# A change to a kernel

A Trainium2 kernel in raw Bass. Each change is traced through the code before it is run; then its result is given, and at the end why.

## The inputs

From the reference program:

~~~python
kernel_name = 'mk_prb_d1_jaxref_r8_77c25b'
~~~

The reference program's inputs, by name, type and shape:

~~~text
L0_attn_source: float32 [32, 256, 128]
L0_attn_Wq: float32 [16, 128, 64]
L0_attn_bq: float32 [16, 64]
L0_attn_Wk: float32 [16, 128, 64]
L0_attn_bk: float32 [16, 64]
L0_attn_Wv: float32 [16, 128, 64]
L0_attn_bv: float32 [16, 64]
L0_attn_Wc: float32 [1024, 128]
L0_attn_bc: float32 [128]
L0_ffn_gate_w: float32 [8, 128]
L0_ffn_gate_b: float32 [8]
L0_ffn_w1: float32 [8, 256, 128]
L0_ffn_b1: float32 [8, 256]
L0_ffn_w3: float32 [8, 256, 128]
L0_ffn_b3: float32 [8, 256]
L0_ffn_w2: float32 [8, 128, 128]
L0_ffn_b2: float32 [8, 128]
L0_ffn_sw1: float32 [256, 128]
L0_ffn_sb1: float32 [256]
L0_ffn_sw3: float32 [256, 128]
L0_ffn_sb3: float32 [256]
L0_ffn_sw2: float32 [128, 128]
L0_ffn_sb2: float32 [128]
~~~

## The kernel

This version passes the check below. Parts that the changes do not touch are left out, as marked.

~~~python
from contextlib import ExitStack
import numpy as np
import concourse.bass as bass
from concourse import mybir
ALU = mybir.AluOpType
ACT = mybir.ActivationFunctionType
AX = mybir.AxisListType
F32 = mybir.dt.float32
F32R = mybir.dt.float32r
I32 = mybir.dt.int32
U32 = mybir.dt.uint32
P = 128
H, DK = 16, 64
PAIRS = H // 2
STEPS = PAIRS
E = 8
NE = E + 1
LIMIT = 7.0
ALPHA = 1.702
EPS = 1e-5
MASKED = -1e30
GROUP = 4
HALVES = 2
FIRST_R, END_R = 6, 30
R_PER_SEQ = STEPS - 2
def is_int(v):
    return isinstance(v, int)
def units_before(b):
    if is_int(b) and b <= FIRST_R:
        return 2 * b
    if is_int(b) and b > END_R:
        return 2 * FIRST_R + STEPS * (END_R - FIRST_R) + 2 * (b - END_R)
    return STEPS * b - (STEPS - 2) * FIRST_R
def adds_before(b):
    if is_int(b):
        if b <= FIRST_R:
            return max(b - 1, 0)
        n = FIRST_R - 1 + 1 + 3
        if b <= END_R:
            return n + 7 * (b - FIRST_R - 1)
        n += 7 * (END_R - FIRST_R - 1) + 4
        return n + (b - END_R - 1)
    return 7 * b + (FIRST_R + 3 - 7 * (FIRST_R + 1))
def add_index_of_seq(b):
    late = 3 if not is_int(b) or FIRST_R <= b < END_R else 0
    return adds_before(b + 1) + late
def add_index_of_tile(b, j):
    if j >= 3:
        return adds_before(b + 1) + j - 3
    late = 0 if is_int(b) and b == FIRST_R else 3
    return adds_before(b) + late + 1 + j
# ... lines 52 to 56 left out
        there = not is_int(b) or 0 <= b < end
        self.shared = there and s < 2
        self.routed = there and s >= 2 and routing
        self.there = self.shared or self.routed
        self.tt, self.j, self.b = s, s - 2, b
# ... lines 62 to 66 left out
def build(nc, source, Wq, bq, Wk, bk, Wv, bv, Wc, bc, gate_w, gate_b, w1, b1, w3, b3, w2, b2,
          sw1, sb1, sw3, sb3, sw2, sb2, out):
    B, L, D = source.shape
    assert D == P and L == 2 * P
    KT = L // P
    TILES = B * KT
    TOKENS = TILES * P
    GROUPS = TILES // GROUP
    HT = TILES // HALVES
    RT = 2 * HT + E
    assert RT * HALVES == R_PER_SEQ * (END_R - FIRST_R)
    SCALE = float(DK) ** -0.5
    QCOLS = [L - P * kt for kt in range(KT)]
    QOFF = [sum(QCOLS[:kt]) for kt in range(KT)]
    SW = sum(QCOLS)
    HALF_SEQS = B // HALVES
    SMALL, CONSTS = 6, 7
    RT_CHOSEN, RT_STEPS = 25, 52
    x_rows = source.rearrange("b l d -> (b l) d")
    out_rows = out.rearrange("b l d -> (b l) d")
    xnT_dram = nc.dram_tensor("xnT_dram", (B, P, 2 * L), F32).ap()
    xn_dram = nc.dram_tensor("xn_dram", (TOKENS + P, P), F32).ap()
    sum_dram = nc.dram_tensor("sum_dram", (TOKENS + P, P), F32).ap()
    slots_dram = [nc.dram_tensor(f"slots_dram{h}", (P * RT, 2), I32).ap() for h in range(HALVES)]
    ctx = ExitStack()
    with ctx:
        def sb(name, shape, dt=F32):
            return ctx.enter_context(nc.sbuf_tensor(name, shape, dt))
        def ps(name):
            return ctx.enter_context(nc.psum_tensor(name, [P, 512], F32))
        def sem(name):
            return ctx.enter_context(nc.semaphore(name))
        ident = sb("ident", [P, P])
# ... lines 100 to 102 left out
        before = sb("before", [P, P], F32R)
# ... lines 104 to 144 left out
        pairs = sb("pairs", [P, HALVES, 2, HT, 2], I32)
        slot_row = sb("slot_row", [P, HALVES, 2, HT], U32)
        tile_e = sb("tile_e", [P, RT])
        tile_expert = sb("tile_expert", [P, HALVES * RT], I32)
        slots = sb("slots", [P, HALVES * RT, 2], I32)
# ... lines 150 to 160 left out
        xu = sb("xu", [P, 2, P])
        xuT = [sb(f"xuT{part}", [P, 2, P], F32R) for part in range(2)]
# ... lines 163 to 171 left out
        p_qk, p_v, p_s0, p_s1, p_o, p_acc, p_h, p_t = [ps(n) for n in
            ("p_qk", "p_v", "p_s0", "p_s1", "p_o", "p_acc", "p_h", "p_t")]
# ... lines 174 to 192 left out
        slots_init = sem("slots_init")
# ... lines 194 to 207 left out
        rt = sem("rt")
        gate_sub = sem("gate_sub")
        gate_exp = sem("gate_exp")
        counted = sem("counted")
        scattered = sem("scattered")
        slots_in = sem("slots_in")
        xT_in = [sem(f"xT_in{i}") for i in range(2)]
        qk_proj = sem("qk_proj")
        qk_ready = sem("qk_ready")
# ... lines 217 to 220 left out
        v_proj = sem("v_proj")
        v_scaled = sem("v_scaled")
        av_done = sem("av_done")
        heads_ready = sem("heads_ready")
# ... lines 225 to 229 left out
        xuT_done = sem("xuT_done")
        xuT_hi = sem("xuT_hi")
        xuT_lo = sem("xuT_lo")
# ... lines 233 to 241 left out
        aT_ready = sem("aT_ready")
        yu_done = sem("yu_done")
        yu_ready = sem("yu_ready")
        out_stored = sem("out_stored")
        waits_apart = sem("waits_apart")
        def apart(eng):
            eng.sem_inc(waits_apart, 1)
        def unit(b, s):
            return Unit(b, s, B)
        def group_at(b, s, late):
            if not is_int(b):
                return None
            k = STEPS * b + s - late
            g = k // 2 + 1
            return g if k >= 0 and k % 2 == 0 and g < GROUPS else None
        def half_at(b, s, late):
            if not is_int(b):
                return None
            for h in range(HALVES):
                if STEPS * b + s == 2 * (GROUPS // HALVES * (h + 1) - 2) + 3 + late:
                    return h
            return None
        def w13_raw(e):
            return raw[:, 2 + e % 2, 0:4 * P].rearrange("p (w u d) -> p w u d", w=2, u=2)
        def w2_raw():
            return raw[:, 0:2, :].rearrange("p a b -> p (a b)")[:, 0:NE * P].rearrange("p (e f) -> p e f", e=NE)
# ... lines 268 to 270 left out
        def main_loop(eng, sequence):
            for i in range(FIRST_R // 2 + 1):
                for par in range(2):
                    sequence(i, par)
            with eng.Fori(FIRST_R // 2 + 1, END_R // 2) as i:
                for par in range(2):
                    sequence(i, par)
            for i in range(END_R // 2, B // 2):
                for par in range(2):
                    sequence(i, par)
        @block.sync
        def _(sp):
# ... lines 283 to 297 left out
            def load_x(g):
                sp.dma_start(xg[:, g % 2], x_rows[g * GROUP * P:(g + 1) * GROUP * P].rearrange("(t p) d -> p t d", p=P)).then_inc(xg_in[g % 2], 16)
# ... lines 300 to 325 left out
            def store_xn(g):
                sp.wait_ge(xn_done, g + 1)
                sp.dma_start(xn_dram[g * GROUP * P:(g + 1) * GROUP * P].rearrange("(t p) d -> p t d", p=P), xg[:, g % 2]).then_inc(xn_stored[g % 2], 16)
            def store_xnT(g):
                sp.wait_ge(xnT_lo, g + 1)
                for part in range(2):
                    n = GROUP // KT
                    dst = xnT_dram[g * n:(g + 1) * n].rearrange("s p (a l) -> p s a l", a=2)[:, :, part]
                    sp.dma_start(dst, xnT[part][:, g % 2].bitcast(F32).rearrange("p (s l) -> p s l", l=L)).then_inc(xnT_stored[g % 2], 16)
            def load_seq(b, par):
                sp.dma_start(xT[par][:, :, :].bitcast(F32).rearrange("p a l -> p (a l)"),
                             xnT_dram[bass.ds(b, 1)].rearrange("s p n -> (s p) n")).then_inc(xT_in[par], 16)
            def copy_out(lo, hi):
                def rows(t):
                    return t[lo:hi].rearrange("(a r) d -> a (r d)", a=P)
                sp.dma_start(rows(out_rows), rows(sum_dram)).then_inc(out_stored, 16)
            store_xn(0)
            store_xnT(0)
            sp.wait_ge(xnT_stored[0], 32)
            load_seq(0, 0)
# ... lines 346 to 349 left out
            for b in range(FIRST_R):
                for s in range(STEPS):
# ... lines 352 to 358 left out
                    g = group_at(b, s, 1)
                    if g is not None:
                        store_xnT(g)
                    h = half_at(b, s, 6)
                    if h is not None:
                        sp.wait_ge(scattered, 16 * 2 * HT * (h + 1))
                        sp.dma_start(slots[:, h * RT:(h + 1) * RT, :].rearrange("p j c -> p (j c)"),
                                     slots_dram[h].rearrange("(p j) c -> p (j c)", p=P)).then_inc(slots_in, 16)
                sp.wait_ge(qk_proj, PAIRS * (b + 1))
                g = (b + 2) // (GROUP // KT)
                sp.wait_ge(xnT_stored[g % 2], 32 * (g // 2 + 1))
                load_seq(b + 2, b % 2)
            def reload(i0, i1):
                with sp.Fori(i0, i1) as i:
                    for par in range(2):
                        sp.wait_ge(qk_proj, PAIRS * (2 * i + par + 1))
                        apart(sp)
                        load_seq(2 * i + par + 2, par)
            last = RT - 1
# ... lines 378 to 389 left out
        def _(pool):
            for t in (b13, bvr, b2r):
                pool.memset(t[:, :].bitcast(F32), 0.0).then_inc(zeroed, 1)
            pool.memset(ident[:, :], 0.0).then_inc(zeroed, 1)
            pool.memset(mask[:, :], 0.0).then_inc(zeroed, 1)
            pool.memset(before_f[:, :], 1.0).then_inc(zeroed, 1)
# ... lines 396 to 400 left out
            pool.affine_select(out=before_f[:, :], in_=before_f[:, :], compare_op=ALU.is_ge, fill=0.0,
                               base=-1, pattern=[[1, P]], channel_multiplier=-1).then_inc(consts, 1)
            pool.iota(token_no[:, :], [[P, TILES]], base=0, channel_multiplier=1).then_inc(consts, 1)
            pool.iota(tile_no[:, :], [[1, RT]], base=0, channel_multiplier=0,
                      allow_small_or_imprecise_dtypes=True).then_inc(consts, 1)
            empty = raw[:, 2, 0:2 * RT].bitcast(I32).rearrange("p (j c) -> p j c", c=2)
            pool.wait_ge(wT_done, NE)
            pool.iota(empty[:, :, 0], [[0, RT]], base=TOKENS, channel_multiplier=1).then_inc(consts, 1)
            pool.memset(empty[:, :, 1], 0).then_inc(consts, 1)
            pool.wait_ge(consts, CONSTS)
            for h in range(HALVES):
                pool.dma_start(slots_dram[h].rearrange("(p j) c -> p (j c)", p=P), empty.rearrange("p j c -> p (j c)")).then_inc(slots_init, 16)
            def scatter_slots(h):
                pool.wait_ge(slots_init, 16 * HALVES)
                pool.wait_ge(rt, RT_STEPS * (h + 1))
                for c in range(2):
                    for t in range(HT):
                        pool.indirect_dma_start(
                            out=slots_dram[h][:, :], out_offset=bass.IndirectOffsetOnAxis(ap=slot_row[:, h, c, t:t + 1], axis=0),
                            in_=pairs[:, h, c, t, :], in_offset=None).then_inc(scattered, 16)
            def gather(u):
                if is_int(u.r) and u.r in (0, RT):
                    pool.wait_ge(slots_in, 16 * (u.r // RT + 1))
                if not is_int(u.r) and u.j == 0:
                    pool.wait_ge(slots_in, 16 * HALVES)
                if not is_int(u.r) or u.r >= R_PER_SEQ:
                    pool.wait_ge(added, 16 * (add_index_of_tile(u.b - 1, u.j) + 1))
                pool.tensor_copy(slot[:, u.j, :], slots[:, bass.ds(u.r, 1), :].rearrange("p a c -> p (a c)")).then_inc(slot_ready, 1)
                if not is_int(u.r) or u.r >= 2:
                    pool.wait_ge(xuT_done, u.r - 1)
                    apart(pool)
                pool.wait_ge(slot_ready, u.r + 1)
                apart(pool)
                pool.indirect_dma_start(out=xu[:, u.j % 2, :], out_offset=None, in_=xn_dram[:, :],
                                        in_offset=bass.IndirectOffsetOnAxis(ap=slot[:, u.j, 0:1].bitcast(U32), axis=0)).then_inc(xu_in[u.j % 2], 16)
            def before_add(n):
                if is_int(n) and n == 0:
                    pool.wait_ge(sum_init, 16 * 6)
                else:
                    pool.wait_ge(added, 16 * n)
                    apart(pool)
            def add_tile(u):
                pool.wait_ge(yu_ready, u.r + 1)
                apart(pool)
                before_add(add_index_of_tile(u.b, u.j))
                pool.indirect_dma_start(out=sum_dram[:, :], out_offset=bass.IndirectOffsetOnAxis(ap=slot[:, u.j, 0:1].bitcast(U32), axis=0),
                                        in_=yu[:, u.q, :], in_offset=None, compute_op=ALU.add).then_inc(added, 16)
            def add_seq(b, par):
                pool.wait_ge(y_ready, b + 1)
                apart(pool)
                before_add(add_index_of_seq(b))
                pool.dma_start(sum_dram[bass.ds(b * L, L)].rearrange("(t p) d -> p t d", p=P), yout[par][:, :, :],
                               accum_op=ALU.add).then_inc(added, 16)
            def sequence(i, par):
                b = 2 * i + par
                for s in range(STEPS):
                    h = half_at(b, s, 5)
                    if h is not None:
                        scatter_slots(h)
                    nxt = unit(b, s + 2)
                    if s + 2 < STEPS and nxt.routed:
                        gather(nxt)
                    u = unit(b, s - 3)
                    if u.routed:
                        add_tile(u)
                    if s == 3 and not (is_int(b) and b == 0):
                        add_seq(b - 1, 1 - par)
# ... lines 468 to 470 left out
        def _(act):
            for i in range(3):
                act.wait_ge(raw_qkv_in, 48)
                act.activation(wqkv[0][:, i, :], raw[:, i, :], ACT.Copy).then_inc(qkv_hi, 1)
            def load_stats(g):
                act.dma_start(xs[:, g % 2], x_rows[g * 2 * GROUP * P:(g + 1) * 2 * GROUP * P].rearrange("(t p) d -> p t d", p=P)).then_inc(xs_in[g % 2], 16)
            for e in range(NE):
# ... lines 478 to 482 left out
                for w in range(2):
                    act.activation(w13[0][:, (4 * e + 2 * w) * P:(4 * e + 2 * w + 2) * P].rearrange("p (two j) -> p two j", two=2),
                                   p_s[e % 2][:, 2 * P * w:2 * P * (w + 1)].rearrange("p (j two) -> p two j", two=2),
                                   ACT.Copy).then_inc(wT_hi, 1)
            for k, bank in enumerate((p_o, p_h, p_t)):
                n = min(4, NE - 4 * k)
                act.wait_ge(wT_done, NE + k + 1)
                act.activation(w2T[:, 4 * k * P:(4 * k + n) * P], bank[:, 0:n * P], ACT.Copy, scale=0.5).then_inc(w2T_ready, 1)
            act.activation(gateT[0][:, :], p_t[:, P:P + E], ACT.Copy).then_inc(wT_hi, 1)
            act.wait_ge(moments_done, 1)
            act.activation(rstd[:, :], rstd[:, :], ACT.Sqrt).then_inc(std_done, 1)
            def split_xnT(g):
                act.wait_ge(xnT_done, g + 1)
                if g >= 2:
                    act.wait_ge(xnT_stored[g % 2], 32 * (g // 2))
                act.activation(xnT[0][:, g % 2, :], p_t[:, :], ACT.Copy).then_inc(xnT_hi, 1)
            def copy_logits(g):
                act.wait_ge(gate_done, g + 1)
                act.activation(logits[:, g * GROUP:(g + 1) * GROUP, :].rearrange("p t e -> p (t e)"), p_t[:, 0:GROUP * E],
                               ACT.Copy).then_inc(logits_ready, 1)
            def qk_evac(b, p):
                act.wait_ge(qk_proj, PAIRS * b + p + 1)
                for j in range(2):
                    ins = act.activation(qk[:, p % 2, j, :], p_qk[:, j * L:(j + 1) * L], ACT.Identity, bias=bqk[:, j, p:p + 1])
                ins.then_inc(qk_ready, 1)
            def exps(b, p, hh):
                if hh == 0 and not (is_int(b) and b == 0 and p < 2):
                    act.wait_ge(av_done, PAIRS * b + p - 1)
                act.wait_ge(masked, 2 * (PAIRS * b + p) + hh + 1)
                for kt in range(KT):
                    cols = slice(QOFF[kt], QOFF[kt] + QCOLS[kt])
                    ins = act.activation(probs[:, p % 2, hh, cols], masked_s[:, p % 2, hh, cols], ACT.Exp,
                                         bias=neg_max[:, p % 2, hh, kt:kt + 1], scale=-1.0,
                                         accum_out=denom[:, p % 2, kt, hh:hh + 1])
                ins.then_inc(probs_ready, 1)
            def heads_evac(b, p):
                act.wait_ge(av_done, PAIRS * b + p + 1)
                if not (is_int(b) and b == 0 and p < 2):
                    act.wait_ge(wc_done, PAIRS * b + p - 1)
                act.activation(headsT[:, p % 2, :], p_o[:, 0:L], ACT.Copy).then_inc(heads_ready, 1)
            def split_xu(u):
                act.wait_ge(xuT_done, u.r + 1)
                act.activation(xuT[0][:, u.q, :], p_t[:, 0:P], ACT.Copy).then_inc(xuT_hi, 1)
            def copy_h1(u):
                act.wait_ge(h_done, u.n + 1)
                act.activation(h1[:, u.q, :], p_h[:, 0:2 * P], ACT.Copy).then_inc(h1_copied, 1)
            def tanh(u):
                act.wait_ge(g_ready, u.n + 1)
                act.activation(th[:, u.q, :], gmin[:, u.q, :], ACT.Tanh, scale=ALPHA / 2).then_inc(tanh_done, 1)
            def evac_aT(u):
                act.wait_ge(aT_done, u.n + 1)
                act.activation(aT[:, u.q, :], p_t[:, P:2 * P], ACT.Copy).then_inc(aT_ready, 1)
            def weigh(u):
                act.wait_ge(yu_done, u.r + 1)
                if not is_int(u.r) or u.r >= 2:
                    b, j = (u.b, u.j - 2) if u.j >= 2 else (u.b - 1, u.j + R_PER_SEQ - 2)
                    act.wait_ge(added, 16 * (add_index_of_tile(b, j) + 1))
                act.activation(yu[:, u.q, :], p_t[:, 2 * P:3 * P], ACT.Copy, scale=weight_of_slot[:, u.j, :]).then_inc(yu_ready, 1)
            def sequence(i, par):
                b = 2 * i + par
                for s in range(STEPS):
                    g = group_at(b, s, 1)
                    if g is not None:
                        split_xnT(g)
                    g = group_at(b, s, 2)
                    if g is not None:
                        copy_logits(g)
                    u = unit(b, s + 1)
                    if s + 1 < STEPS and u.routed:
                        split_xu(u)
                    exps(b, s, 0)
                    if unit(b, s - 1).there:
                        evac_aT(unit(b, s - 1))
                    exps(b, s, 1)
                    if unit(b, s).there:
                        copy_h1(unit(b, s))
                    if s + 1 < PAIRS:
                        qk_evac(b, s + 1)
                    elif not (is_int(b) and b == B - 1):
                        qk_evac(b + 1, 0)
                    if unit(b, s).there:
                        tanh(unit(b, s))
                    if unit(b, s - 2).routed:
                        weigh(unit(b, s - 2))
                    if not (is_int(b) and b == 0 and s == 0):
                        heads_evac(*((b, s - 1) if s else (b - 1, PAIRS - 1)))
                    h = half_at(b, s, 1)
                    if h is not None:
                        act.wait_ge(gate_sub, h + 1)
                        act.activation(score[:, :, :], score[:, :, :], ACT.Exp).then_inc(gate_exp, 1)
# ... lines 573 to 578 left out
        def _(pe):
            def three(dst, stat, mov, start, stop, **kw):
                pe.matmul(dst, stat[0], mov[0], start=start, stop=False, **kw)
                pe.matmul(dst, stat[1], mov[0], start=False, stop=False, **kw)
                return pe.matmul(dst, stat[0], mov[1], start=False, stop=stop, **kw)
# ... lines 584 to 599 left out
            def wait_turned(b, s):
                if STEPS * b + s >= 2:
                    pe.wait_ge(aT_ready, units_before(b) + min(max(s - 1, 0), 2))
            def turn_xn(g, b, s):
                pe.wait_ge(xn_done, g + 1)
                if g >= 1:
                    pe.wait_ge(logits_ready, g)
                wait_turned(b, s)
                for t in range(GROUP):
                    ins = pe.transpose(p_t[:, t * P:(t + 1) * P], xg[:, g % 2, t, :], ident[:, :])
                ins.then_inc(xnT_done, 1)
            def gate(g, b, s):
                pe.wait_ge(xnT_lo, g + 1)
                wait_turned(b, s)
                for t in range(GROUP):
                    cols = slice(t * P, (t + 1) * P)
                    ins = three(p_t[:, t * E:(t + 1) * E], [xnT[k][:, g % 2, cols] for k in range(2)],
                                [gateT[k][:, :] for k in range(2)], start=True, stop=True, skip_group_check=True)
                ins.then_inc(gate_done, 1)
            def count_tokens(h, b):
                pe.wait_ge(hgl_done, units_before(b + 1))
                pe.wait_ge(rt, RT_STEPS * h + RT_CHOSEN)
                m = chosen[:, :, :].rearrange("p t e -> p (t e)")
                pe.matmul(p_h[:, 0:HT * E], before[:, :], m, start=True, stop=True, skip_group_check=True)
                pe.matmul(p_h[:, HT * E:2 * HT * E], ones[:, :], m, start=True, stop=True, skip_group_check=True).then_inc(counted, 1)
            def turn_xu(u):
                pe.wait_ge(xu_in[u.j % 2], 16 * ((u.r - u.j % 2) // 2 + 1) if is_int(u.r) else 8 * (u.r - u.j % 2) + 16)
                if not is_int(u.r) or u.r >= 1:
                    pe.wait_ge(yu_ready, outs_before(u))
                pe.wait_ge(aT_ready, units_before(u.b) + (u.tt - 2))
                pe.transpose(p_t[:, 0:P], xu[:, u.j % 2, :], ident[:, :]).then_inc(xuT_done, 1)
            def outs_before(u):
                base = R_PER_SEQ * (u.b - FIRST_R)
                s = u.tt - 1
                return base - 1 if s == 1 else base + max(s - 4, 0)
            def unit_in(u, par):
                if not (is_int(u.n) and u.n == 0):
                    pe.wait_ge(hgl_done, u.n)
                for h in range(HALVES):
                    if u.tt == 0 and is_int(u.b) and half_at(u.b - 1, 2, 3) == h:
                        pe.wait_ge(rt, RT_STEPS * (h + 1))
                if u.shared:
                    stat = [xT[par][:, k, u.tt * P:(u.tt + 1) * P] for k in range(2)]
                    w, bias = [w[:, E * 4 * P:] for w in w13], b13[:, E * 4 * P:]
                else:
                    pe.wait_ge(xuT_lo, u.r + 1)
                    stat = [xuT[k][:, u.q, :] for k in range(2)]
                    at = bass.ds(expert[u.j] * (4 * P), 4 * P)
                    w, bias = [w[:, at] for w in w13], b13[:, at]
                three(p_h[:, :], stat, w, start=True, stop=False)
                pe.matmul(p_h[:, :], ones2[:, :], bias, start=False, stop=True).then_inc(h_done, 1)
            def unit_turn(u, b, s):
                pe.wait_ge(a_ready, u.n + 1)
                g = group_at(b, s, 1)
                if g is not None:
                    pe.wait_ge(xnT_lo, g + 1)
                g = group_at(b, s, 2)
                if g is not None:
                    pe.wait_ge(logits_ready, g + 1)
                nxt = unit(b, s + 1)
                if s + 1 < STEPS and nxt.routed:
                    pe.wait_ge(xuT_lo, nxt.r + 1)
                if unit(b, s - 3).routed:
                    pe.wait_ge(yu_ready, unit(b, s - 3).r + 1)
                pe.transpose(p_t[:, P:2 * P], act_a[:, u.q, :], ident[:, :]).then_inc(aT_done, 1)
            def unit_out(u, b, s):
                pe.wait_ge(aT_ready, u.n + 1)
                nxt = unit(b, s - 1)
                if nxt.there:
                    pe.wait_ge(aT_ready, nxt.n + 1)
                if u.shared:
                    pe.matmul(p_acc[:, u.tt * P:(u.tt + 1) * P], aT[:, u.q, :], w2T[:, E * P:], start=False, stop=False,
                              skip_group_check=True)
                else:
                    at = bass.ds(expert[u.j] * P, P)
                    dst = p_t[:, 2 * P:3 * P]
                    pe.matmul(dst, aT[:, u.q, :], w2T[:, at], start=True, stop=False, skip_group_check=True)
                    pe.matmul(dst, ones2[:, :], b2r[:, at], start=False, stop=True, skip_group_check=True).then_inc(yu_done, 1)
            def project_qk(b, p, par):
                if p == 0:
                    pe.wait_ge(xT_in[par], 16 * ((b - par) // 2 + 1) if is_int(b) else 8 * (b - par) + 16)
                if not (is_int(b) and b == 0 and p == 0):
                    pe.wait_ge(qk_ready, PAIRS * b + p)
                for j in range(2):
                    ins = three(p_qk[:, j * L:(j + 1) * L], [w[:, j, p * P:(p + 1) * P] for w in wqkv],
                                [xT[par][:, k, :] for k in range(2)], start=True, stop=True)
                ins.then_inc(qk_proj, 1)
            def scores(b, p):
                pe.wait_ge(qk_ready, PAIRS * b + p + 1)
                for hh in range(2):
                    if not (is_int(b) and b == 0 and p == 0):
                        pe.wait_ge(masked, 2 * (PAIRS * b + p) + hh - 1)
                    rows = slice(DK * hh, DK * (hh + 1))
                    for kt in range(KT):
                        ins = pe.matmul(p_s[hh][:, QOFF[kt]:QOFF[kt] + QCOLS[kt]],
                                        qk[rows, p % 2, 1, kt * P:(kt + 1) * P], qk[rows, p % 2, 0, kt * P:L],
                                        start=True, stop=True, skip_group_check=True)
                    ins.then_inc(scores_done, 1)
            def project_v(b, g, par):
                if not (is_int(b) and b == 0 and g == 0):
                    pe.wait_ge(v_scaled, PAIRS * b + 2 * g)
                cols = slice(g * 2 * P, (g + 1) * 2 * P)
                for kt in range(KT):
                    dst = p_v[:, kt * 2 * P:(kt + 1) * 2 * P]
                    three(dst, [xT[par][:, k, kt * P:(kt + 1) * P] for k in range(2)],
                          [w[:, 2, cols] for w in wqkv], start=True, stop=False)
                    ins = pe.matmul(dst, ones2[:, :], bvr[:, cols], start=False, stop=True)
                ins.then_inc(v_proj, 1)
            def values(b, p):
                pe.wait_ge(v_scaled, PAIRS * b + p + 1)
                if not (is_int(b) and b == 0 and p == 0):
                    pe.wait_ge(heads_ready, PAIRS * b + p)
                for kt in range(KT):
                    for hh in range(2):
                        rows = slice(DK * hh, DK * (hh + 1))
                        ins = pe.matmul(p_o[rows, kt * P:L], vs[:, p % 2, kt, rows],
                                        probs[:, p % 2, hh, QOFF[kt]:QOFF[kt] + QCOLS[kt]],
                                        start=(kt == 0), stop=(kt == KT - 1), skip_group_check=True)
                ins.then_inc(av_done, 1)
            def out_projection(b, p):
                pe.wait_ge(heads_ready, PAIRS * b + p + 1)
                if p == 0 and not (is_int(b) and b == 0):
                    pe.wait_ge(y_ready, b)
                for tt in range(KT):
                    ins = pe.matmul(p_acc[:, tt * P:(tt + 1) * P], headsT[:, p % 2, tt * P:(tt + 1) * P], wc[:, p, :],
                                    start=(p == 0 and tt == 0), stop=False, skip_group_check=True)
                ins.then_inc(wc_done, 1)
            def pair_before(b, s, late):
                if s >= late:
                    return b, s - late
                return None if is_int(b) and b == 0 else (b - 1, s - late + PAIRS)
            expert = [None] * R_PER_SEQ
            def load_expert(r, j):
                expert[j] = pe.value_load(tile_expert[0:1, bass.ds(r, 1)], min_val=0, max_val=E - 1)
            def sequence(i, par):
                b = 2 * i + par
                r0 = R_PER_SEQ * (b - FIRST_R)
                for s in range(STEPS):
                    g = group_at(b, s, 1)
                    if g is not None:
                        turn_xn(g, b, s)
                    g = group_at(b, s, 2)
                    if g is not None:
                        gate(g, b, s)
                    h = half_at(b, s, 3)
                    if h is not None:
                        count_tokens(h, b)
                    nxt = unit(b, s + 1)
                    if s + 1 < STEPS and nxt.routed:
                        if is_int(nxt.r) and nxt.r % RT == 0:
                            pe.wait_ge(rt, RT_STEPS * (nxt.r // RT + 1))
                        turn_xu(nxt)
                    scores(b, s)
                    if unit(b, s - 1).there:
                        unit_turn(unit(b, s - 1), b, s)
                    u = unit(b, s)
                    if u.routed:
                        load_expert(u.r, u.j)
                    if u.there:
                        unit_in(u, par)
                    if s % 2 == 0:
                        project_v(b, s // 2, par)
                    if s + 1 < PAIRS:
                        project_qk(b, s + 1, par)
                    elif not (is_int(b) and b == B - 1):
                        project_qk(b + 1, 0, 1 - par)
                    if pair_before(b, s, 2):
                        out_projection(*pair_before(b, s, 2))
                    u = unit(b, s - 2)
                    if u.there:
                        if u.routed and s < 2:
                            load_expert(u.r, u.j)
                        unit_out(u, b, s)
                    if pair_before(b, s, 1):
                        values(*pair_before(b, s, 1))
            turn_xn(0, 0, 0)
            gate(0, 0, 0)
            pe.wait_ge(weights_ready, 3)
            pe.wait_ge(bias_in, 16 * 8)
            pe.wait_ge(small_in, 16 * SMALL)
            pe.wait_ge(logits_ready, 1)
            project_qk(0, 0, 0)
            main_loop(pe, sequence)
            out_projection(B - 1, PAIRS - 2)
            values(B - 1, PAIRS - 1)
            out_projection(B - 1, PAIRS - 1)
        @block.vector
        def _(dve):
# ... lines 788 to 798 left out
            def by_parity(t, k):
                return t[:, :].rearrange("p (j two) -> p two j", two=2) if k == 0 else t[:, :]
            def as_parity(t, k):
                return t[:, :].rearrange("p (two j) -> p two j", two=2) if k == 0 else t[:, :]
            for k in range(3):
                dve.tensor_copy(as_parity(bias_rows[1][k], k), by_parity(bias_rows[0][k], k)).then_inc(bias_hi, 1)
            for k in range(3):
                dve.wait_ge(bias_hi, k + 1)
                dve.tensor_tensor(as_parity(bias_rows[2][k], k), by_parity(bias_rows[0][k], k), as_parity(bias_rows[1][k], k).bitcast(F32),
                                  ALU.subtract).then_inc(bias_lo, 1)
            for i in range(3):
                dve.wait_ge(qkv_hi, i + 1)
# ... lines 811 to 816 left out
            def statistics(g):
                dve.wait_ge(xs_in[g % 2], 16 * (g // 2 + 1))
                for t in range(2 * GROUP):
                    ins = dve.bn_stats(stats[:, g % 2, t, :], xs[:, g % 2, t, :])
                ins.then_inc(stats_done, 1)
                dve.wait_ge(stats_done, g + 1)
                for t in range(2 * GROUP):
                    ins = dve.bn_aggr(moments[:, 2 * GROUP * g + t, :], stats[:, g % 2, t, :])
                return ins
# ... lines 826 to 828 left out
                    def halves(t):
                        return t[:, (4 * e + 2 * w) * P:(4 * e + 2 * w + 2) * P].rearrange("p (two j) -> p two j", two=2)
# ... lines 831 to 844 left out
            def normalise(g):
                dve.wait_ge(xg_in[g % 2], 16 * (g // 2 + 1))
                for t in range(GROUP):
                    n = g * GROUP + t
                    ins = dve.tensor_scalar(xg[:, g % 2, t, :], xg[:, g % 2, t, :], moments[:, n, 0:1], rstd[:, n:n + 1],
                                            ALU.subtract, ALU.mult)
                ins.then_inc(xn_done, 1)
            def split_xnT(g):
                dve.wait_ge(xnT_hi, g + 1)
                if g >= 2:
                    dve.wait_ge(xnT_stored[g % 2], 32 * (g // 2))
                dve.tensor_tensor(xnT[1][:, g % 2, :], p_t[:, :], xnT[0][:, g % 2, :].bitcast(F32), ALU.subtract).then_inc(xnT_lo, 1)
            k = [0]
            def then(ins):
                k[0] += 1
                ins.then_inc(rt, 1)
                dve.wait_ge(rt, k[0])
            def over_experts(t):
                return t[:, :].unsqueeze(2).to_broadcast([P, HT, E])
            def subtract_max(h):
                lg = logits[:, h * HT:(h + 1) * HT, :]
                dve.wait_ge(logits_ready, GROUPS // HALVES * (h + 1))
                then(dve.tensor_reduce(red[0][:, :], lg, AX.X, ALU.max))
                dve.tensor_tensor(score[:, :, :], lg, over_experts(red[0]), ALU.subtract).then_inc(gate_sub, 1)
# ... lines 869 to 920 left out
            def mask_and_max(b, p):
                for hh in range(2):
                    if hh == 0 and not (is_int(b) and b == 0 and p < 2):
                        dve.wait_ge(probs_ready, 2 * (PAIRS * b + p - 1))
                        apart(dve)
                    dve.wait_ge(scores_done, 2 * (PAIRS * b + p) + hh + 1)
                    apart(dve)
                    for kt in range(KT):
                        cols = slice(QOFF[kt], QOFF[kt] + QCOLS[kt])
                        ins = dve.tensor_tensor_reduce(out=masked_s[:, p % 2, hh, cols], in0=p_s[hh][:, cols],
                                                       in1=mask[:, 0:QCOLS[kt]], scale=-SCALE, scalar=-MASKED,
                                                       op0=ALU.add, op1=ALU.min, accum_out=neg_max[:, p % 2, hh, kt:kt + 1])
                    ins.then_inc(masked, 1)
            def scale_values(b, p):
                dve.wait_ge(probs_ready, 2 * (PAIRS * b + p) + 2)
                dve.reciprocal(rdenom[:, p % 2], denom[:, p % 2]).then_inc(rdenom_done, 1)
                dve.wait_ge(rdenom_done, PAIRS * b + p + 1)
                dve.wait_ge(v_proj, PAIRS // 2 * b + p // 2 + 1)
                if not (is_int(b) and b == 0 and p < 2):
                    dve.wait_ge(av_done, PAIRS * b + p - 1)
                dve.tensor_tensor(vs[:, p % 2].rearrange("p t (h k) -> p t h k", h=2),
                                  p_v[:, :].rearrange("p (t h k) -> p t h k", t=KT, h=4)[:, :, 2 * (p % 2):2 * (p % 2) + 2, :],
                                  rdenom[:, p % 2].unsqueeze(3).to_broadcast([P, KT, 2, DK]), ALU.mult).then_inc(v_scaled, 1)
            def split_xu(u):
                dve.wait_ge(xuT_hi, u.r + 1)
                dve.tensor_tensor(xuT[1][:, u.q, :], p_t[:, 0:P], xuT[0][:, u.q, :].bitcast(F32), ALU.subtract).then_inc(xuT_lo, 1)
            def unit_product(u):
                dve.wait_ge(h1_copied, u.n + 1)
                dve.tensor_tensor(hgl[:, u.q, :], p_h[:, 2 * P:4 * P], h1[:, u.q, :], ALU.mult).then_inc(hgl_done, 1)
                dve.wait_ge(hgl_done, u.n + 1)
                dve.tensor_scalar(gmin[:, u.q, :], hgl[:, u.q, 0:P], LIMIT, None, ALU.min).then_inc(g_ready, 1)
                dve.tensor_scalar(lclip[:, u.q, :], hgl[:, u.q, P:2 * P], LIMIT, -LIMIT, ALU.min, ALU.max).then_inc(l_ready, 1)
            def unit_gate(u):
                dve.wait_ge(tanh_done, u.n + 1)
                dve.scalar_tensor_tensor(out=tg[:, u.q, :], in0=th[:, u.q, :], scalar=1.0, in1=gmin[:, u.q, :],
                                         op0=ALU.add, op1=ALU.mult).then_inc(tg_done, 1)
                dve.wait_ge(tg_done, u.n + 1)
                if not (is_int(u.n) and u.n < 2):
                    dve.wait_ge(aT_done, u.n - 1)
                dve.scalar_tensor_tensor(out=act_a[:, u.q, :], in0=lclip[:, u.q, :], scalar=1.0, in1=tg[:, u.q, :],
                                         op0=ALU.add, op1=ALU.mult).then_inc(a_ready, 1)
            def finish(b, par):
                dve.wait_ge(wc_done, PAIRS * (b + 1))
                if not (is_int(b) and b < 2):
                    dve.wait_ge(added, 16 * (add_index_of_seq(b - 2) + 1))
                dve.tensor_tensor(yout[par][:, :, :], p_acc[:, 0:L].rearrange("p (t d) -> p t d", t=KT),
                                  out_bias[:, 2, :].unsqueeze(1).to_broadcast([P, KT, P]), ALU.add).then_inc(y_ready, 1)
            def sequence(i, par):
                b = 2 * i + par
                for s in range(STEPS):
                    g = group_at(b, s, 1)
                    if g is not None:
                        split_xnT(g)
                    if s + 1 < STEPS and unit(b, s + 1).routed:
                        split_xu(unit(b, s + 1))
                    if s == 2 and not (is_int(b) and b == 0):
                        finish(b - 1, 1 - par)
                    mask_and_max(b, s)
                    if unit(b, s).there:
                        unit_product(unit(b, s))
                    scale_values(b, s)
                    if unit(b, s).there:
                        unit_gate(unit(b, s))
                    g = group_at(b, s, 0)
                    if g is not None:
                        normalise(g)
                    for late, stage in ((0, subtract_max), (2, choose), (3, place)):
                        h = half_at(b, s, late)
                        if h is not None:
                            stage(h)
# ... lines 991 to 994 left out
_INS = ["source", "Wq", "bq", "Wk", "bk", "Wv", "bv", "Wc", "bc"], ["gate_w", "gate_b", "w1", "b1", "w3", "b3", "w2", "b2",
        "sw1", "sb1", "sw3", "sb3", "sw2", "sb2"]
def kernel(**inputs):
    import numpy as np
    import concourse.bacc as bacc
    from concourse.bass_utils import run_bass_kernel_spmd
    nc = bacc.Bacc("TRN2", target_bir_lowering=False, num_devices=1)
    names = [f"L0_attn_{n}" for n in _INS[0]] + [f"L0_ffn_{n}" for n in _INS[1]]
    arrays = {f"in_{n}": np.ascontiguousarray(inputs[n]) for n in names}
    args = [nc.dram_tensor(n, a.shape, F32, kind="ExternalInput").ap() for n, a in arrays.items()]
    out = nc.dram_tensor("out_0", arrays["in_L0_attn_source"].shape, F32, kind="ExternalOutput").ap()
    build(nc, *args, out)
    return run_bass_kernel_spmd(nc, [arrays], core_ids=[0]).results[0]["out_0"]
~~~

## The check

Each version is built for the chip and then run in the instruction-level simulator with its race detector on. The run must end, and the outputs must be finite and agree with the reference within bounds. A version can fail by a data race, a semaphore race, a deadlock, NaN or inf, wrong values, a read of memory that it has not written, or a refusal by the build. The simulator fills memory that was never written with NaN and refuses most reads of bytes that still belong to an earlier tile. The race detector takes semaphore waits and drains, with what follows from them, as order. Queue order serves between TensorE's matmuls and transposes, except in the row-tile case below; on another engine it does not order a compute instruction's write after an earlier compute instruction's read, whatever the distance. It also counts as data races, when nothing orders them, two engines on one PSUM bank and 32-partition quadrant, reads included; two matmuls from different row tiles of one tiling mode into one bank and quadrant; and two Pool instructions in which different Q7 cores both read or both write the same 16 partitions, the cores being counted from each operand's start partition. A wait on an engine's compute instruction covers its earlier compute instructions. Most reads of SBUF or PSUM bytes last written under another tensor's name are refused, padding included.

## Change 1, to the kernel above

~~~diff
--- before.py
+++ after.py
@@ -80,6 +80,8 @@
     QOFF = [sum(QCOLS[:kt]) for kt in range(KT)]
     SW = sum(QCOLS)
     HALF_SEQS = B // HALVES
+    SCATTERS = 5
+    SCATTER_STEPS = -(-2 * HT // SCATTERS)
     SMALL, CONSTS = 6, 7
     RT_CHOSEN, RT_STEPS = 25, 52
     x_rows = source.rearrange("b l d -> (b l) d")
@@ -339,6 +341,10 @@
                 def rows(t):
                     return t[lo:hi].rearrange("(a r) d -> a (r d)", a=P)
                 sp.dma_start(rows(out_rows), rows(sum_dram)).then_inc(out_stored, 16)
+            def load_slots(h):
+                sp.wait_ge(scattered, 16 * 2 * HT * (h + 1))
+                sp.dma_start(slots[:, h * RT:(h + 1) * RT, :].rearrange("p j c -> p (j c)"),
+                             slots_dram[h].rearrange("(p j) c -> p (j c)", p=P)).then_inc(slots_in, 16)
             store_xn(0)
             store_xnT(0)
             sp.wait_ge(xnT_stored[0], 32)
@@ -359,19 +365,18 @@
                     g = group_at(b, s, 1)
                     if g is not None:
                         store_xnT(g)
-                    h = half_at(b, s, 6)
+                    h = half_at(b, s, 4 + SCATTER_STEPS)
                     if h is not None:
-                        sp.wait_ge(scattered, 16 * 2 * HT * (h + 1))
-                        sp.dma_start(slots[:, h * RT:(h + 1) * RT, :].rearrange("p j c -> p (j c)"),
-                                     slots_dram[h].rearrange("(p j) c -> p (j c)", p=P)).then_inc(slots_in, 16)
-                sp.wait_ge(qk_proj, PAIRS * (b + 1))
+                        load_slots(h)
+                sp.wait_ge(v_proj, PAIRS // 2 * (b + 1))
                 g = (b + 2) // (GROUP // KT)
                 sp.wait_ge(xnT_stored[g % 2], 32 * (g // 2 + 1))
                 load_seq(b + 2, b % 2)
+            load_slots(HALVES - 1)
             def reload(i0, i1):
                 with sp.Fori(i0, i1) as i:
                     for par in range(2):
-                        sp.wait_ge(qk_proj, PAIRS * (2 * i + par + 1))
+                        sp.wait_ge(v_proj, PAIRS // 2 * (2 * i + par + 1))
                         apart(sp)
                         load_seq(2 * i + par + 2, par)
             last = RT - 1
@@ -410,14 +415,15 @@
             pool.wait_ge(consts, CONSTS)
             for h in range(HALVES):
                 pool.dma_start(slots_dram[h].rearrange("(p j) c -> p (j c)", p=P), empty.rearrange("p j c -> p (j c)")).then_inc(slots_init, 16)
-            def scatter_slots(h):
-                pool.wait_ge(slots_init, 16 * HALVES)
-                pool.wait_ge(rt, RT_STEPS * (h + 1))
-                for c in range(2):
-                    for t in range(HT):
-                        pool.indirect_dma_start(
-                            out=slots_dram[h][:, :], out_offset=bass.IndirectOffsetOnAxis(ap=slot_row[:, h, c, t:t + 1], axis=0),
-                            in_=pairs[:, h, c, t, :], in_offset=None).then_inc(scattered, 16)
+            def scatter_slots(h, part):
+                if part == 0:
+                    pool.wait_ge(slots_init, 16 * HALVES)
+                    pool.wait_ge(rt, RT_STEPS * (h + 1))
+                for n in range(part * SCATTERS, min((part + 1) * SCATTERS, 2 * HT)):
+                    c, t = divmod(n, HT)
+                    pool.indirect_dma_start(
+                        out=slots_dram[h][:, :], out_offset=bass.IndirectOffsetOnAxis(ap=slot_row[:, h, c, t:t + 1], axis=0),
+                        in_=pairs[:, h, c, t, :], in_offset=None).then_inc(scattered, 16)
             def gather(u):
                 if is_int(u.r) and u.r in (0, RT):
                     pool.wait_ge(slots_in, 16 * (u.r // RT + 1))
@@ -454,9 +460,10 @@
             def sequence(i, par):
                 b = 2 * i + par
                 for s in range(STEPS):
-                    h = half_at(b, s, 5)
-                    if h is not None:
-                        scatter_slots(h)
+                    for part in range(SCATTER_STEPS):
+                        h = half_at(b, s, 4 + part)
+                        if h is not None:
+                            scatter_slots(h, part)
                     nxt = unit(b, s + 2)
                     if s + 2 < STEPS and nxt.routed:
                         gather(nxt)
@@ -522,7 +529,7 @@
                 act.activation(headsT[:, p % 2, :], p_o[:, 0:L], ACT.Copy).then_inc(heads_ready, 1)
             def split_xu(u):
                 act.wait_ge(xuT_done, u.r + 1)
-                act.activation(xuT[0][:, u.q, :], p_t[:, 0:P], ACT.Copy).then_inc(xuT_hi, 1)
+                act.activation(xuT[0][:, u.q, :], p_o[:, L:L + P], ACT.Copy).then_inc(xuT_hi, 1)
             def copy_h1(u):
                 act.wait_ge(h_done, u.n + 1)
                 act.activation(h1[:, u.q, :], p_h[:, 0:2 * P], ACT.Copy).then_inc(h1_copied, 1)
@@ -547,19 +554,19 @@
                     g = group_at(b, s, 2)
                     if g is not None:
                         copy_logits(g)
+                    if s + 1 < PAIRS:
+                        qk_evac(b, s + 1)
+                    elif not (is_int(b) and b == B - 1):
+                        qk_evac(b + 1, 0)
+                    exps(b, s, 0)
                     u = unit(b, s + 1)
                     if s + 1 < STEPS and u.routed:
                         split_xu(u)
-                    exps(b, s, 0)
                     if unit(b, s - 1).there:
                         evac_aT(unit(b, s - 1))
                     exps(b, s, 1)
                     if unit(b, s).there:
                         copy_h1(unit(b, s))
-                    if s + 1 < PAIRS:
-                        qk_evac(b, s + 1)
-                    elif not (is_int(b) and b == B - 1):
-                        qk_evac(b + 1, 0)
                     if unit(b, s).there:
                         tanh(unit(b, s))
                     if unit(b, s - 2).routed:
@@ -622,16 +629,10 @@
                 m = chosen[:, :, :].rearrange("p t e -> p (t e)")
                 pe.matmul(p_h[:, 0:HT * E], before[:, :], m, start=True, stop=True, skip_group_check=True)
                 pe.matmul(p_h[:, HT * E:2 * HT * E], ones[:, :], m, start=True, stop=True, skip_group_check=True).then_inc(counted, 1)
-            def turn_xu(u):
+            def turn_xu(u, b, s):
                 pe.wait_ge(xu_in[u.j % 2], 16 * ((u.r - u.j % 2) // 2 + 1) if is_int(u.r) else 8 * (u.r - u.j % 2) + 16)
-                if not is_int(u.r) or u.r >= 1:
-                    pe.wait_ge(yu_ready, outs_before(u))
-                pe.wait_ge(aT_ready, units_before(u.b) + (u.tt - 2))
-                pe.transpose(p_t[:, 0:P], xu[:, u.j % 2, :], ident[:, :]).then_inc(xuT_done, 1)
-            def outs_before(u):
-                base = R_PER_SEQ * (u.b - FIRST_R)
-                s = u.tt - 1
-                return base - 1 if s == 1 else base + max(s - 4, 0)
+                pe.wait_ge(heads_ready, PAIRS * b + s - 1)
+                pe.transpose(p_o[:, L:L + P], xu[:, u.j % 2, :], ident[:, :]).then_inc(xuT_done, 1)
             def unit_in(u, par):
                 if not (is_int(u.n) and u.n == 0):
                     pe.wait_ge(hgl_done, u.n)
@@ -656,9 +657,6 @@
                 g = group_at(b, s, 2)
                 if g is not None:
                     pe.wait_ge(logits_ready, g + 1)
-                nxt = unit(b, s + 1)
-                if s + 1 < STEPS and nxt.routed:
-                    pe.wait_ge(xuT_lo, nxt.r + 1)
                 if unit(b, s - 3).routed:
                     pe.wait_ge(yu_ready, unit(b, s - 3).r + 1)
                 pe.transpose(p_t[:, P:2 * P], act_a[:, u.q, :], ident[:, :]).then_inc(aT_done, 1)
@@ -705,8 +703,10 @@
                           [w[:, 2, cols] for w in wqkv], start=True, stop=False)
                     ins = pe.matmul(dst, ones2[:, :], bvr[:, cols], start=False, stop=True)
                 ins.then_inc(v_proj, 1)
-            def values(b, p):
+            def values(b, p, turned):
                 pe.wait_ge(v_scaled, PAIRS * b + p + 1)
+                if turned:
+                    pe.wait_ge(xuT_lo, turned.r + 1)
                 if not (is_int(b) and b == 0 and p == 0):
                     pe.wait_ge(heads_ready, PAIRS * b + p)
                 for kt in range(KT):
@@ -744,34 +744,34 @@
                     h = half_at(b, s, 3)
                     if h is not None:
                         count_tokens(h, b)
-                    nxt = unit(b, s + 1)
-                    if s + 1 < STEPS and nxt.routed:
-                        if is_int(nxt.r) and nxt.r % RT == 0:
-                            pe.wait_ge(rt, RT_STEPS * (nxt.r // RT + 1))
-                        turn_xu(nxt)
                     scores(b, s)
+                    u, out_u, nxt = unit(b, s), unit(b, s - 2), unit(b, s + 1)
+                    if s + 1 == STEPS or not nxt.routed:
+                        nxt = None
+                    if u.routed:
+                        if is_int(u.r) and u.r % RT == 0:
+                            pe.wait_ge(rt, RT_STEPS * (u.r // RT + 1))
+                        load_expert(u.r, u.j)
+                    if out_u.routed and s < 2:
+                        load_expert(out_u.r, out_u.j)
+                    if nxt:
+                        turn_xu(nxt, b, s)
                     if unit(b, s - 1).there:
                         unit_turn(unit(b, s - 1), b, s)
-                    u = unit(b, s)
-                    if u.routed:
-                        load_expert(u.r, u.j)
                     if u.there:
                         unit_in(u, par)
                     if s % 2 == 0:
                         project_v(b, s // 2, par)
-                    if s + 1 < PAIRS:
-                        project_qk(b, s + 1, par)
+                    if s + 2 < PAIRS:
+                        project_qk(b, s + 2, par)
                     elif not (is_int(b) and b == B - 1):
-                        project_qk(b + 1, 0, 1 - par)
+                        project_qk(b + 1, s + 2 - PAIRS, 1 - par)
                     if pair_before(b, s, 2):
                         out_projection(*pair_before(b, s, 2))
-                    u = unit(b, s - 2)
-                    if u.there:
-                        if u.routed and s < 2:
-                            load_expert(u.r, u.j)
-                        unit_out(u, b, s)
+                    if out_u.there:
+                        unit_out(out_u, b, s)
                     if pair_before(b, s, 1):
-                        values(*pair_before(b, s, 1))
+                        values(*pair_before(b, s, 1), nxt)
             turn_xn(0, 0, 0)
             gate(0, 0, 0)
             pe.wait_ge(weights_ready, 3)
@@ -779,9 +779,10 @@
             pe.wait_ge(small_in, 16 * SMALL)
             pe.wait_ge(logits_ready, 1)
             project_qk(0, 0, 0)
+            project_qk(0, 1, 0)
             main_loop(pe, sequence)
             out_projection(B - 1, PAIRS - 2)
-            values(B - 1, PAIRS - 1)
+            values(B - 1, PAIRS - 1, None)
             out_projection(B - 1, PAIRS - 1)
         @block.vector
         def _(dve):
@@ -943,7 +944,7 @@
                                   rdenom[:, p % 2].unsqueeze(3).to_broadcast([P, KT, 2, DK]), ALU.mult).then_inc(v_scaled, 1)
             def split_xu(u):
                 dve.wait_ge(xuT_hi, u.r + 1)
-                dve.tensor_tensor(xuT[1][:, u.q, :], p_t[:, 0:P], xuT[0][:, u.q, :].bitcast(F32), ALU.subtract).then_inc(xuT_lo, 1)
+                dve.tensor_tensor(xuT[1][:, u.q, :], p_o[:, L:L + P], xuT[0][:, u.q, :].bitcast(F32), ALU.subtract).then_inc(xuT_lo, 1)
             def unit_product(u):
                 dve.wait_ge(h1_copied, u.n + 1)
                 dve.tensor_tensor(hgl[:, u.q, :], p_h[:, 2 * P:4 * P], h1[:, u.q, :], ALU.mult).then_inc(hgl_done, 1)
@@ -971,11 +972,11 @@
                     g = group_at(b, s, 1)
                     if g is not None:
                         split_xnT(g)
-                    if s + 1 < STEPS and unit(b, s + 1).routed:
-                        split_xu(unit(b, s + 1))
                     if s == 2 and not (is_int(b) and b == 0):
                         finish(b - 1, 1 - par)
                     mask_and_max(b, s)
+                    if s + 1 < STEPS and unit(b, s + 1).routed:
+                        split_xu(unit(b, s + 1))
                     if unit(b, s).there:
                         unit_product(unit(b, s))
                     scale_values(b, s)
~~~

### Trace

1. Hunks in order.
- Constants: SCATTERS, SCATTER_STEPS.
- SP: `load_slots` (scattered, slots_in, slots) moves to late `4 + SCATTER_STEPS`, with the second half's call after the loop. The xT reload waits on v_proj instead of qk_proj.
- Pool: the scatters are split into parts.
- ACT: split_xu reads `p_o[:, L:L + P]`; qk_evac moves above exps, split_xu below exps hh 0.
- PE: turn_xu writes p_o and waits on heads_ready. unit_turn loses its xuT_lo wait and values gains one. load_expert and its rt wait move. project_qk runs one pair earlier, with a prologue call.
- DVE: split_xu reads p_o, after mask_and_max.

2. Scatter counts. RT * 2 = 6 * 24 = 144, so RT = 72, HT = 32, TILES = 64, B = 32, GROUPS = 16. There are 64 scatters per half and SCATTER_STEPS = ceil(64/5) = 13. Part 0 issues n = 0..4, part 6 issues 30..34 (crossing c at 32), part 12 issues 60..63. `half_at` matches global step 15+late for h=0 and 31+late for h=1, so Pool steps are 19..31 and 35..47. All 64 are issued, all at integer b. `place` runs at 18 and 34, before part 0. pairs and slot_row are indexed by h, so half 1 does not overwrite half 0.

3. SP load positions. h=0: step 32, b=4 s=0. h=1: step 48, outside `range(FIRST_R)`, hence `load_slots(HALVES - 1)` after it. Each half is loaded once. The wait for half 1 is 16*64*2 = 2048, the full count. Can SP block there while Pool needs it? Pool through step 47 needs sequences up to 6 or 7; load_seq(6) is issued at the end of b=4 and load_seq(7) before this call. No cycle.

4. Can half 1's scatters meet SP's wait for 1024? Formerly that wait, at step 21, preceded load_seq(4), on which DVE's step 34 depended. Now the next gated load is load_seq(6), while half 1 may start at step 35. So no printed semaphore holds half 1's increments behind SP's wait. The Trainium skill's DMA page says queue order is not completion order and warns about in-flight DMAs sharing a semaphore. On the printed lines this is a real weakening. Its size: half 0's last part is issued at step 31, and half 1's first scatter needs a further rt chain through choose and place. Is there a comparable wait in the old code? `pool.wait_ge(slots_in, 16 * (u.r // RT + 1))` with value 16 has two SP DMAs feeding one semaphore, and that version passed. This does not prove tolerance for this wait. It stays open as the main risk.

5. slots_in at r=0, Pool step 48: needs 16. Half 0's load was issued at step 32, half 1's may be in flight, and the copy reads slots[0]. The issue order on SP is half 0 first, as before. In the Fori, j==0 waits for 32, and a symbolic r begins at b=8. The destinations are disjoint.

6. xT reload. The last readers of xT for b: unit_in at s=0,1; project_qk(b,7) at s=5; project_v(b,3) at s=6, the fourth v_proj increment of that b. In step 6 project_v precedes project_qk(b+1,0), which reads the other parity. `PAIRS // 2 * (b + 1)`: 4 for b=0, 24 for b=5, symbolic afterwards. The wait covers earlier PE reads. project_qk(b+1,0) at s=6 needs load_seq(b+1), released by v_proj 4b in the previous sequence. That is available.

7. Projection pipeline. The prologue projects 0, then 1 once qk_ready >= 1. Step 0 projects 2 after qk_ready >= 2. ACT's step 0 starts with qk_evac(0,1), needing qk_proj 2, already issued by the prologue. The ACT prologue is left out, but its old exps(0,0) needed pair 0 evacuated first. Step 3: project 5 waits for 8b+5, evacuation of pair 4 at ACT's step 3, whose projection was PE's step 2. Steps 6 and 7 project b+1's pairs 0 and 1; for b=31 both are skipped, after pair 7 at s=5. No cycle.

8. Does the earlier qk_evac(b,s+1) overwrite `qk[:, (s+1) % 2]` while scores(b,s-1) reads it? In step s-1 ACT passed `act.wait_ge(masked, 2 * (PAIRS * b + p) + hh + 1)` for hh=1, and DVE's masked followed scores_done for both heads. The reads are finished.

9. p_o before turn_xu at step s. Its last writer was values(b,s-2), read by heads_evac(b,s-2), which raises heads_ready to 8b+s-1. That is the wait: s=1 gives 8b, the previous sequence's pair 7; s=6 gives 8b+5. The bank is free of ACT.

10. After turn_xu: ACT reads on xuT_done, DVE on xuT_hi, so they do not meet in the bank. values(b,s-1,nxt) waits for xuT_lo = nxt.r+1 before writing. heads_evac(b,s-1) waits for values' av_done, and the next turn_xu waits for that evacuation. At s=7 nxt is None and no transpose is pending. The PSUM page lets a group's first matmul clear the whole bank's bits. The transpose lies between complete values groups, so no partial sum is lost. Columns 256..383 and values' 0..255 fit in 512.

11. Deadlock through xuT_lo? values at step s needs DVE split, which needs ACT split after exps(b,s,0). That needs masked for the first head and av_done 8b+s-1, meaning values(b,s-2) from step s-1. scores(b,s) is issued ahead of turn_xu. DVE's mask needs both score heads, already issued. finish(b-1) at s=2 needs wc_done 8b, from PE's step 1. The chain ends.

12. p_t after the removed waits. DVE no longer reads it for xu, so unit_turn's xuT_lo wait has no target there. weigh remains guarded by `pe.wait_ge(yu_ready, unit(b, s - 3).r + 1)`. Evacuation of the previous aT is covered by unit_out's aT_ready; for the second shared unit, a_ready follows tanh, which ACT issues after evac_aT. Closed.

13. xuT buffers. Slot q is rewritten only after xuT_done of the unit two later, a PE instruction behind the old unit_in. xu is still guarded by xuT_done in gather. Both p_o reads are legal for ACT and DVE, with DVE taking one PSUM input.

14. load_expert. Its first use is r=0 at b=6 s=2, after rt >= 52; unit_in at b=5 already waited for 104. The s<2 reload fills j=4,5 for the previous sequence before unit_out, while steps 0 and 1 have shared units. The registers hold the right experts.

15. Weighing. The riskiest new access is the xu transpose in p_o, closed by `pe.wait_ge(heads_ready, PAIRS * b + s - 1)` before it and xuT_lo in values after it. The open point is step 4, a possible semaphore race on scattered. Expected: a pass, with a semaphore race as the leading alternative.

Verdict before the run: it passes the check (chance of passing: 73 in 100).

### Result

The version failed with a semaphore race.

~~~text
SemaphoreRace: Pool (I-573) increments semaphore 142:scattered from 1024 to 1040 and is not ordered after SP (I-255)'s wait for it >= 1024, which can be met by Pool (I-389) (incremented it to 96), Pool (I-392) (incremented it to 112), Pool (I-395) (incremented it to 128), Pool (I-398) (incremented it to 144), Pool (I-401) (incremented it to 160), Pool (I-404) (incremented it to 176), Pool (I-407) (incremented it to 192), Pool (I-410) (incremented it to 208), Pool (I-413) (incremented it to 224), Pool (I-416) (incremented it to 240), Pool (I-419) (incremented it to 256), Pool (I-422) (incremented it to 272), Pool (I-425) (incremented it to 288), Pool (I-428) (incremented it to 304), Pool (I-431) (incremented it to 320), Pool (I-434) (incremented it to 336), Pool (I-437) (incremented it to 352), Pool (I-440) (incremented it to 368), Pool (I-443) (incremented it to 384), Pool (I-446) (incre
~~~

## Trying a fix

Step 4 left this open. I-573 is half 1's first scatter, raising `scattered` from 1024 to 1040; I-255 is SP's half 0 wait for 1024, and neither order holds. The message is cut within the counted increments. Half 1 must start after half 0's `slots_in`.

~~~diff
--- before.py
+++ after.py
@@ -419,4 +419,6 @@
                 if part == 0:
                     pool.wait_ge(slots_init, 16 * HALVES)
+                    if h:
+                        pool.wait_ge(slots_in, 16 * h)
                     pool.wait_ge(rt, RT_STEPS * (h + 1))
                 for n in range(part * SCATTERS, min((part + 1) * SCATTERS, 2 * HT)):
~~~

SP issues half 0's slot load after its wait for 1024, so Pool's wait for `slots_in` at 16 puts every half 1 scatter behind that wait. It also orders half 1's load after Pool's wait for 16. The load is issued at step 32 and Pool waits at step 35; the load needs only scatters issued by step 31, so no cycle appears. The remaining risk is a second fault in the moved bank `p_o` or the earlier projections. Chance of passing: 87 in 100.

The patched version passed the check.

The run confirms that Pool's new wait orders half 1's scatters behind SP's wait; the patched version was not run on a chip. The patch cures the fault and gives up any overlap of half 0's slot load with those scatters. "the load needs only scatters issued by step 31" is false: SP's program order also puts it behind waits on `v_proj` (16) and `xnT_stored`. "must start after" overstates: a semaphore per half, for `scattered` and for `slots_in`, would serve.

## Why change 1 failed

By the check's rule, an increment that a wait did not count but that can fill its count must be ordered after that wait or after the increments it counted. Half 1's scatters had neither order: no wait put them behind SP's wait, or behind the completions of all the counted scatters.

In the passing kernel SP's wait stood at step 21, before load_seq(4). Sequence 4's scores, and so DVE's step 34, depended on that load.

The Trainium skill's DMA page warns of the same hazard on the chip: early engine completions of a later DMA can fill the count before an earlier one has landed. SP could then load `slots` from a table missing entries. The window is narrow, since half 0's last scatters go out at step 31 (not run).

The trace in hindsight. Step 4 found the fault and let it go. It wrote that "no printed semaphore holds half 1's increments behind SP's wait", and nothing orders them after the counted scatters' completions either. It then leaned on `pool.wait_ge(slots_in, 16 * (u.r // RT + 1))` having passed, where both increments come from SP's loads. That says nothing about increments from Pool's scatters, and a pass elsewhere is no order.

Step 15 called the p_o transpose the riskiest new access, though steps 9 and 10 had closed it, and kept this certain lack of order only as the leading alternative to a pass. The check asks for order in the dependencies, so the "further rt chain" and the four-step gap only lower the odds on a chip.

Step 5 likewise took "The issue order on SP is half 0 first" as an answer for slots_in, although the DMA page says completion is not FIFO per issuing engine. In the patched version Pool has waited for 16 before half 1's load can be issued, so that sharing is ordered too.

The step counts and semaphore values of steps 2 and 3 hold on recount. Step 3's "needs sequences up to 6 or 7" does not: step 47 lies in sequence 5, and the last such wait before it, in `add_seq(4)` at step 43, needs only `finish(4)` from DVE's sequence 5. The overcount leaves its "No cycle" standing.

To carry over. When a wait on a cumulative semaphore moves later, find what kept the next batch's increments behind it and check that the path still exists. If the trace shows no such path, and none behind the increments that the wait counts, and the next batch's increments can fill the count, that is a semaphore race, however many steps lie between.
